# A change to a kernel

A Trainium2 kernel in raw Bass. Each change is traced through the code before it is run; then its result is given, and at the end why.

## The inputs

The reference program's inputs, by name, type and shape:

~~~text
x: float32 [16, 64, 256]
ctx_512: float32 [16, 64, 64]
L0_xattn_Wq: float32 [2048, 256]
L0_xattn_w_kc_q: float32 [16, 128, 192]
L0_xattn_w_kc_kv: float32 [16, 128, 64]
L0_xattn_W_qr: float32 [16, 192, 64]
L0_xattn_W_kr: float32 [16, 64, 64]
L0_xattn_Wo: float32 [256, 2048]
L0_ffn_router_w: float32 [16, 256]
L0_ffn_expert_bias: float32 [16]
L0_ffn_gate_proj: float32 [16, 256, 224]
L0_ffn_up_proj: float32 [16, 256, 224]
L0_ffn_down_proj: float32 [16, 224, 256]
~~~

## The kernel

This version passes the check below. Parts that the changes do not touch are left out, as marked.

~~~python
from contextlib import ExitStack
import numpy as np
# ... lines 3 to 8 stand in the diff
AX = mybir.AxisListType
P = 128
B, S, D = 16, 64, 256
L, DC = 64, 64
H, K, CQ, R = 16, 128, 192, 64
E, F, TOPK = 16, 224, 4
T = B * S // P
IC = D // P
# ... lines 17 to 24 stand in the diff
        def sem(name):
            return es.enter_context(nc.semaphore(name))
        X = sb("X", [P, T, D])
# ... lines 28 to 41 stand in the diff
        KCB = WORK[0:CQ - P, H * K:].rearrange("p (h k) -> p h k", h=H)
        STAGE = sb("STAGE", [P, 2 * H * D])
        WQ = STAGE[:, 0:H * D].rearrange("p (h i) -> p h i", h=H)
        WO = STAGE[:, H * D:].rearrange("p (h i) -> p h i", h=H)
        WD = STAGE[0:FH, :].rearrange("p (e c i) -> p e c i", e=E, c=2)
        KCKV = sb("KCKV", [P, H, DC])
# ... lines 48 to 56 stand in the diff
        MX = sb("MX", [P, 2, NP])
        SM = sb("SM", [P, 2, NP])
        RI = sb("RI", [P, 2, NP])
# ... lines 60 to 62 left out
        RSTD = sb("RSTD", [P, T])
        ST62 = sb("ST62", [P, 6])
        MV2 = sb("MV2", [P, 2])
# ... lines 66 to 78 stand in the diff
        I4F = sb("I4F", [P, TOPK])
        D4 = sb("D4", [P, TOPK])
# ... lines 81 to 89 stand in the diff
        ACT_T = CA[0:FH, :, :].rearrange("p h d -> p (h d)")[:, 0:4 * P].rearrange("p (b c n) -> p b c n", b=2, c=2)
        bank = [es.enter_context(nc.psum_tensor(f"bank{i}", [P, 512], F32)) for i in range(8)]
        ld = {n: sem(f"ld_{n}") for n in ("x", "kv", "const", "qr", "kc0", "kc1", "wq0", "wq1", "kckv", "wo0", "wo1",
                                          "router", "wgu", "wd")}
        absorb_done = sem("absorb_done")
        setup = sem("setup")
        ln_stats, ln_aggr, ln_eps, ln_rstd, ln_done = (sem(n) for n in ("ln_stats", "ln_aggr", "ln_eps", "ln_rstd", "ln_done"))
        ropa, ropb, ropc = sem("rope_cos"), sem("rope_sin"), sem("rope_done")
        xt_done, xt_evac = sem("xt_done"), sem("xt_evac")
        kvt_done, kvt_evac = sem("kvt_done"), sem("kvt_evac")
        c_done, c_evac = sem("c_done"), sem("c_evac")
        ek_done, ek_evac = sem("ek_done"), sem("ek_evac")
        m_done, m_evac = sem("m_done"), sem("m_evac")
        n_done, n_evac = sem("n_done"), sem("n_evac")
        g_done, g_evac_a, g_evac_v = sem("g_done"), sem("g_evac_act"), sem("g_evac_dve")
        s_done, max_done, sub_done, exp_done = sem("s_done"), sem("max_done"), sem("sub_done"), sem("exp_done")
        sum_done, rcp_done, norm_done = sem("sum_done"), sem("rcp_done"), sem("norm_done")
        pt_done, pt_evac = sem("pt_done"), sem("pt_evac")
        bd_ready = sem("bd_ready")
# ... lines 109 to 128 stand in the diff
                h = slice(8 * g, 8 * g + 8)
                sp.dma_start(KCA[:, h, :], kcqT_a[:, h, :]).then_inc(ld[f"kc{g}"], 16)
                sp.dma_start(KCB[:, h, :], kcqT_b[:, h, :]).then_inc(ld[f"kc{g}"], 16)
            for g in range(2):
                sp.dma_start(WQ[:, 8 * g:8 * g + 8, :], wq[:, 8 * g:8 * g + 8, :]).then_inc(ld[f"wq{g}"], 16)
            sp.dma_start(KCKV[:, :, :], kckv).then_inc(ld["kckv"], 16)
            for g in range(2):
# ... lines 136 to 156 stand in the diff
                gp.tensor_tensor(KT1[:, :, lo:lo + hd], KVD[:, :, src:src + hd],
                                 RS[:, lo:lo + hd].unsqueeze(1).to_broadcast([P, B, hd]), ALU.mult).then_inc(ropa, 1)
            gp.tensor_tensor(KR[:, :, :], KVD[:, :, :], RC[:, :].unsqueeze(1).to_broadcast([P, B, DC]),
                             ALU.mult).then_inc(ropa, 1)
            gp.wait_ge(ropa, 3)
            gp.tensor_tensor(KR[:, :, :], KR[:, :, :], KT1[:, :, :], ALU.add).then_inc(ropc, 1)
            gp.wait_ge(setup, 2)
# ... lines 164 to 169 stand in the diff
                gp.tensor_tensor(BD[:, :, :].rearrange("p b (c d) -> p b c d", c=2),
# ... lines 171 to 179 stand in the diff
            tile(0, first=True)
# ... lines 181 to 189 stand in the diff
                return act.activation(dst, src, ACT.Copy)
            for q in range(4):
                act.wait_ge(xt_done, q + 1)
                evac(XNT[:, :, 2 * q * P:(2 * q + 2) * P],
                     bank[q][:, :].rearrange("p (c n) -> p c n", c=IC)).then_inc(xt_evac, 1)
            for q in range(2):
                act.wait_ge(kvt_done, q + 1)
                evac(KVT[:, 8 * q:8 * q + 8, :],
                     bank[4 + q][:, :].rearrange("p (b l) -> p b l", b=8)).then_inc(kvt_evac, 1)
            for g in range(2):
                h = slice(8 * g, 8 * g + 8)
                act.wait_ge(c_done, g + 1)
                evac(CA[:, h, :], bank[g][:, :].rearrange("p (h d) -> p h d", h=8)).then_inc(c_evac, 1)
                evac(CB[:, h, :], bank[2 + g][0:CQ - P, :].rearrange("p (h d) -> p h d", h=8)).then_inc(c_evac, 1)
            for g in range(2):
                act.wait_ge(ek_done, g + 1)
                evac(EK[:, 8 * g:8 * g + 8, :],
                     bank[4 + g][:, :].rearrange("p (h d) -> p h d", h=8)).then_inc(ek_evac, 1)
            for g in range(4):
                act.wait_ge(m_done, g + 1)
                evac(M[:, :, 4 * g:4 * g + 4, :],
                     bank[6 + g % 2][:, :].rearrange("p (c h d) -> p c h d", c=IC, h=4)).then_inc(m_evac, 1)
# ... lines 212 to 218 stand in the diff
                    act.wait_ge(s_done, 2 * t)
                evac(GD[0:64, 4 * g:4 * g + 4, :, 0:64],
                     bank[g][0:64, :].rearrange("p (q b s) -> p q b s", q=4, b=2)).then_inc(g_evac_a, 1)
            def exp(t, b):
                act.wait_ge(sub_done, 2 * t + b + 1)
                act.activation(PR[:, b, :, :], PR[:, b, :, :], ACT.Exp).then_inc(exp_done, 1)
            def pt(t, b, first=False):
                act.wait_ge(pt_done, 2 * t + b + 1)
                if not first:
                    act.wait_ge(ctx_done, 2 * t + b - 1)
                evac(PT[:, b, :], bank[2 + b][:, :]).then_inc(pt_evac, 1)
# ... lines 230 to 236 stand in the diff
                act.wait_ge(rt, 6 * t + 2)
                act.activation(D4[:, :], D4[:, :], ACT.Exp, accum_out=S4[:, :]).then_inc(top_exp, 1)
            def tile(t, first=False, second=False, last=False):
                exp(t, 0)
                exp(t, 1)
                pt(t, 0, first)
                if not last:
                    g_half(t + 1, 0)
                pt(t, 1, first)
                if not last:
                    g_half(t + 1, 1)
                if not first:
                    xt2(t - 1, second)
                    top(t - 1)
# ... lines 251 to 253 left out
            tile(1, second=True)
            with act.Fori(2, T - 1) as t:
                tile(t)
# ... lines 257 to 279 stand in the diff
            for t in range(T):
                dve.bn_stats(ST6[:, t, :], X[:, t, :]).then_inc(ln_stats, 1)
# ... lines 282 to 285 left out
            dve.tensor_scalar(VE[:, :], MV[:, :, 1], EPS, None, ALU.add).then_inc(ln_eps, 1)
            dve.wait_ge(ln_rstd, 1)
# ... lines 288 to 294 stand in the diff
                    dve.wait_ge(s_done, 2 * t)
                dve.tensor_copy(GD[64:128, 4 * g:4 * g + 4, :, 64:128],
                                bank[g][64:128, :].rearrange("p (q b s) -> p q b s", q=4, b=2)).then_inc(g_evac_v, 1)
            def scores(t, b, first=False):
# ... lines 299 to 301 left out
                dve.tensor_reduce(MX[:, b, :], sc, AX.X, ALU.max).then_inc(max_done, 1)
# ... lines 303 to 305 left out
                dve.tensor_tensor(PR[:, b, :, :], sc, MX[:, b, :].unsqueeze(2).to_broadcast([P, NP, L]),
                                  ALU.subtract).then_inc(sub_done, 1)
            def norm(t, b):
                u = 2 * t + b
                dve.wait_ge(exp_done, u + 1)
                dve.tensor_reduce(SM[:, b, :], PR[:, b, :, :], AX.X, ALU.add).then_inc(sum_done, 1)
# ... lines 312 to 314 left out
                dve.tensor_tensor(PR[:, b, :, :], PR[:, b, :, :], RI[:, b, :].unsqueeze(2).to_broadcast([P, NP, L]),
                                  ALU.mult).then_inc(norm_done, 1)
            def latent(t, b, first=False):
                dve.wait_ge(ctx_done, 2 * t + b + 1)
                if not first:
                    dve.wait_ge(out_done, t)
# ... lines 321 to 327 stand in the diff
                xt = X[:, bass.ds(t, 1), :].rearrange("p a i -> p (a i)")
                dve.tensor_tensor(xt, bank[5][:, 0:D], xt, ALU.add).then_inc(x1_done, 1)
                wait_alone(x1_done, t + 1)
# ... lines 331 to 334 left out
                dve.tensor_scalar(VE2[:, :], MV2[:, 1:2], EPS, None, ALU.add).then_inc(l2_eps, 1)
            def norm2(t, first=False):
# ... lines 337 to 348 stand in the diff
                dve.tensor_scalar(D4[:, :], M8[:, 0:TOPK], M8[:, 0:1], None, ALU.subtract).then_inc(rt, 1)
                dve.max_index(I8[:, :], M8[:, :], LG[:, :]).then_inc(rt, 1)
# ... lines 351 to 370 stand in the diff
                    residual(t - 1)
                norm(t, 0)
                norm(t, 1)
                if not first:
                    norm2(t - 1, second)
                if not last:
                    g_half(t + 1, 0)
# ... lines 378 to 423 stand in the diff
            for g in range(2):
                pe.wait_ge(xt_evac, 4)
# ... lines 426 to 429 left out
                last.then_inc(c_done, 1)
# ... lines 431 to 488 left out
                last.then_inc(s_done, 1)
            def transposed(t, b):
# ... lines 491 to 497 stand in the diff
                pe.wait_ge(bd_ready, t + 1)
                if not first or b:
                    pe.wait_ge(ctx_evac, 2 * t + b)
                pe.matmul(bank[4][:, :], BD[:, b, :], PT[:, b, :], start=True, stop=True).then_inc(ctx_done, 1)
# ... lines 502 to 508 stand in the diff
            def route(t, first=False):
                pe.wait_ge(l2_done, t + 1)
# ... lines 511 to 527 stand in the diff
                    project(t - 1, second)
                transposed(t, 0)
                if not last:
                    queries(t + 1, 0)
                attend(t, 0, first)
                transposed(t, 1)
                if not first:
                    route(t - 1, second)
                if not last:
# ... lines 537 to 591 stand in the diff
    from concourse.bass_utils import run_bass_kernel_spmd
    a = {k: np.asarray(v) for k, v in inputs.items()}
# ... lines 594 to 597 left out
    inv = (np.float32(1.0) / np.float32(10000.0) ** (np.arange(0, DC, 2, dtype=np.float32) / np.float32(DC))).astype(np.float32)
    ang = np.arange(L, dtype=np.float32)[:, None] * inv[None, :]
# ... lines 600 to 611 stand in the diff
        "kcqT_b": w("w_kc_q").transpose(2, 0, 1)[P:],
        "wq": w("Wq").reshape(H, K, D).transpose(1, 0, 2),
        "kckv": w("w_kc_kv").transpose(1, 0, 2),
        "woT": w("Wo").reshape(D, H, K).transpose(2, 1, 0),
        "rwT": f("router_w").reshape(E, IC, P).transpose(2, 1, 0),
# ... lines 617 to 630 stand in the diff
~~~

## The check

Each version is built for the chip and then run in the instruction-level simulator with its race detector on. The run must end, and the outputs must be finite and agree with the reference within bounds. A version can fail by a data race, a semaphore race, a deadlock, NaN or inf, wrong values, a read of memory that it has not written, or a refusal by the build. The simulator fills memory that was never written with NaN and refuses most reads of bytes that still belong to an earlier tile.

## Change 1, to the kernel above

~~~diff
--- before.py
+++ after.py
@@ -3,6 +3,8 @@
 import concourse.bass as bass
 from concourse import mybir
 F32 = mybir.dt.float32
+F16 = mybir.dt.float16
+I32 = mybir.dt.int32
 U32 = mybir.dt.uint32
 ALU = mybir.AluOpType
 ACT = mybir.ActivationFunctionType
@@ -17,8 +19,14 @@
 FH = F // 2
 NP = H // 2
 EPS = 1e-5
-def build(nc, x, ctxd, rope_c, rope_s, wqrT, wkrT, kcqT_a, kcqT_b, wq, kckv, woT,
-          rwT, bias, wgu, wd, ident, half, iota, out):
+XR = D + E
+NT = (B * S * TOPK - E) // P + E
+UN = 4
+NG = -(-NT // UN)
+NOWHERE = 8192
+C_IDN, C_ROPE_C, C_ROPE_S, C_HALF, C_IOTA, C_STEP, C_BELOW, C_G, C_TRI, C_END = (
+    int(v) for v in np.cumsum([0, P, DC, DC, 2, P, T, E * E, 1, P]))
+def build(nc, x, ctxd, const, wqrT, wkrT, kcqT_a, kcqT_b, wq, kckv, woT, rwT, bias, wgu, wd, out):
     with ExitStack() as es:
         def sb(name, shape, dt=F32):
             return es.enter_context(nc.sbuf_tensor(name, shape, dt))
@@ -28,14 +36,20 @@
         XN = sb("XN", [P, T, D])
         XNT = sb("XNT", [P, IC, T * P])
         KVD = sb("KVD", [P, B, DC])
-        RC = sb("RC", [P, DC])
-        RS = sb("RS", [P, DC])
-        HALF = sb("HALF", [P, 2])
+        CN = sb("CN", [P, C_END])
+        IDN = CN[:, C_IDN:C_IDN + P]
+        RC = CN[:, C_ROPE_C:C_ROPE_C + DC]
+        RS = CN[:, C_ROPE_S:C_ROPE_S + DC]
+        HALF = CN[:, C_HALF:C_HALF + 2]
+        IOTA = CN[:, C_IOTA:C_IOTA + E]
+        STEP = CN[:, C_STEP:C_STEP + T]
+        BELOW = CN[:, C_BELOW:C_BELOW + E * E].rearrange("p (e f) -> p e f", e=E)
+        GCOL = CN[:, C_G:C_G + 1]
         KR = sb("KR", [P, B, DC])
-        KT1 = sb("KT1", [P, B, DC])
         KVT = sb("KVT", [P, B, L])
         BD = sb("BD", [P, 2, P])
-        WQR = sb("WQR", [R, H, CQ])
+        QREG = sb("QREG", [P, H * CQ])
+        WQR = QREG[0:R, :].rearrange("p (h q) -> p h q", h=H)
         WKR = sb("WKR", [R, H, DC])
         WORK = sb("WORK", [P, 2 * H * K])
         KCA = WORK[:, 0:H * K].rearrange("p (h k) -> p h k", h=H)
@@ -48,9 +62,10 @@
         CA = sb("CA", [P, H, DC])
         CB = sb("CB", [CQ - P, H, DC])
         EK = sb("EK", [P, H, DC])
+        KT1 = EK
         M = sb("M", [P, IC, H, DC])
         N = sb("N", [P, NP, D])
-        GD = sb("GD", [P, NP, 2, P])
+        GD = QREG[:, 0:NP * 2 * P].rearrange("p (q b n) -> p q b n", q=NP, b=2)
         PR = WORK[:, 0:1024].rearrange("p (b q l) -> p b q l", b=2, q=NP)
         PT = WORK[:, 1024:2048].rearrange("p (b n) -> p b n", b=2)
         CT = WORK[:, 2048:3072].rearrange("p (q n) -> p q n", q=NP)
@@ -66,13 +81,11 @@
         VE2 = sb("VE2", [P, 1])
         RSTD2 = sb("RSTD2", [P, 1])
         MH = sb("MH", [P, 1])
-        XN2 = sb("XN2", [P, D])
-        XN2T = XN[:, :, :].rearrange("p t i -> p (t i)").rearrange("p (c n) -> p c n", c=IC)
+        XE = sb("XE", [P, XR])
+        XN2 = XE[:, 0:D]
         XN2C = sb("XN2C", [P, IC, P])
         RW = sb("RW", [P, IC, E])
         BI = sb("BI", [P, E])
-        IDN = sb("IDN", [P, P])
-        IOTA = sb("IOTA", [P, E])
         LG = sb("LG", [P, E])
         M8 = sb("M8", [P, 8])
         I8 = sb("I8", [P, 8], U32)
@@ -81,9 +94,38 @@
         W4 = sb("W4", [P, TOPK])
         S4 = sb("S4", [P, 1])
         R4 = sb("R4", [P, 1])
-        OH = sb("OH", [P, E, TOPK])
-        OW = sb("OW", [P, E, TOPK])
-        WT = sb("WT", [P, T, E])
+        OH = sb("OH", [P, TOPK, E])
+        OW = sb("OW", [P, TOPK, E])
+        MT = sb("MT", [P, E], F16)
+        IOTAH = sb("IOTAH", [P, P], F16)
+        TRI = sb("TRI", [P, P], F16)
+        ONES = sb("ONES", [P, P], F16)
+        RUN = sb("RUN", [P, E])
+        RK = sb("RK", [P, E])
+        RK4 = sb("RK4", [P, TOPK])
+        RI4 = sb("RI4", [P, TOPK], I32)
+        J4 = sb("J4", [P, TOPK], I32)
+        S4I = sb("S4I", [P, TOPK], I32)
+        S4F = sb("S4F", [P, TOPK])
+        EJ4 = sb("EJ4", [P, TOPK])
+        TOK = sb("TOK", [P, 1])
+        OHS = sb("OHS", [P, TOPK, P], F16)
+        VEJ = sb("VEJ", [P, TOPK, P], F16)
+        CMP = sb("CMP", [P, E, T])
+        TE = sb("TE", [P, E])
+        CUM = sb("CUM", [P, E, E])
+        CI = sb("CI", [P, E])
+        FL = sb("FL", [P, 2, E])
+        EG = sb("EG", [P, 4])
+        TAB = sb("TAB", [1, 2, P], I32)
+        INVF = sb("INVF", [P, P + 1])
+        INVZ = sb("INVZ", [P, P + 1])
+        SLOT = sb("SLOT", [P, P + 1, 2], U32)
+        IDX = sb("IDX", [P, UN, 2], U32)
+        XG = XN[:, 0:5, :].rearrange("p t i -> p (t i)")[:, 0:UN * XR].rearrange("p (u i) -> p u i", u=UN)
+        XGT = XN[:, 5:7, :].rearrange("p t (c n) -> p t c n", c=IC)
+        YW = sb("YW", [P, 2, D])
+        ZERO = sb("ZERO", [P, D])
         WGU = sb("WGU", [P, E, IC, 2 * F])
         SG = WORK[:, 3072:3072 + 2 * F].rearrange("p (b f) -> p b f", b=2)
         AC = WORK[:, 3584:3584 + 2 * F].rearrange("p (b f) -> p b f", b=2)
@@ -109,20 +151,27 @@
         ctx_done, ctx_evac = sem("ctx_done"), sem("ctx_evac")
         out_done, x1_done = sem("out_done"), sem("x1_done")
         l2_stats, l2_aggr, l2_eps, l2_rstd, l2_done = (sem(n) for n in ("l2_stats", "l2_aggr", "l2_eps", "l2_rstd", "l2_done"))
-        xt2_done, xt2_evac, xt2_kept = sem("xt2_done"), sem("xt2_evac"), sem("xt2_kept")
+        xt2_done, xt2_evac = sem("xt2_done"), sem("xt2_evac")
+        ej_done, tok_done, rk_read = sem("ej_done"), sem("tok_done"), sem("rk_read")
         lg_done, lg_read, rt = sem("lg_done"), sem("lg_read"), sem("router_step")
         top_exp, xtra, wt_done = sem("top_exp"), sem("weights_step"), sem("weights_done")
+        casts, mt_done, rk_done, rk = sem("casts"), sem("mt_done"), sem("rk_done"), sem("rank_step")
+        ohs_done, inv_done, tb, tab_done, tab_ready = sem("ohs_done"), sem("inv_done"), sem("table_step"), sem("tab_done"), sem("tab_ready")
+        slots_ready, row_stored, x1_stored, zeroed = sem("slots_ready"), sem("row_stored"), sem("x1_stored"), sem("zeroed")
+        idx_ready, gathered = sem("idx_ready"), [sem(f"gathered{k}") for k in range(UN)]
+        xg_done, xg_evac = sem("xg_done"), sem("xg_evac")
+        scaled, added, merged = sem("scaled"), [sem("added_even"), sem("added_odd")], sem("merged")
         gu_done, silu_done, act_done = sem("gu_done"), sem("silu_done"), sem("act_done")
         at_done, at_evac = sem("at_done"), sem("at_evac")
-        y_done, y_added = sem("y_done"), sem("y_added")
-        stored = sem("stored")
+        y_done = sem("y_done")
+        rows = nc.dram_tensor("rows", (B * S, XR), F32, kind="Internal").ap()
+        odd = nc.dram_tensor("odd", (B * S, D), F32, kind="Internal").ap()
         block = es.enter_context(nc.Block())
         @block.sync
         def _(sp):
             sp.dma_start(X[:, :, :], x).then_inc(ld["x"], 16)
             sp.dma_start(KVD[:, :, :], ctxd).then_inc(ld["kv"], 16)
-            for dst, src in ((RC, rope_c), (RS, rope_s), (IDN, ident), (HALF, half)):
-                sp.dma_start(dst[:, :], src).then_inc(ld["const"], 16)
+            sp.dma_start(CN[:, :], const).then_inc(ld["const"], 16)
             sp.dma_start(WQR[:, :, :], wqrT).then_inc(ld["qr"], 16)
             sp.dma_start(WKR[:, :, :], wkrT).then_inc(ld["qr"], 16)
             for g in range(2):
@@ -136,21 +185,25 @@
                 sp.dma_start(WO[:, 8 * g:8 * g + 8, :], woT[:, 8 * g:8 * g + 8, :]).then_inc(ld[f"wo{g}"], 16)
             for dst, src in ((RW, rwT),):
                 sp.dma_start(dst[:, :, :], src).then_inc(ld["router"], 16)
-            for dst, src in ((BI, bias), (IOTA, iota)):
-                sp.dma_start(dst[:, :], src).then_inc(ld["router"], 16)
+            sp.dma_start(BI[:, :], bias).then_inc(ld["router"], 16)
             sp.dma_start(WGU[:, :, :, :], wgu).then_inc(ld["wgu"], 16)
             sp.wait_ge(m_done, 4)
             sp.wait_ge(n_done, 4)
             sp.dma_start(WD, wd).then_inc(ld["wd"], 16)
-            sp.wait_ge(y_added, E * T)
-            sp.dma_start(out, X[:, :, :]).then_inc(stored, 16)
-            sp.wait_ge(stored, 16)
+            sp.wait_ge(setup, 3)
+            sp.dma_start(odd.rearrange("(t p) i -> p t i", p=P), ZERO[:, :].unsqueeze(1).to_broadcast([P, T, D])).then_inc(zeroed, 16)
+            with sp.Fori(0, T) as t:
+                sp.wait_ge(x1_done, t + 1)
+                sp.dma_start(out[bass.ts(t, P), :], X[:, bass.ds(t, 1), :].rearrange("p a i -> p (a i)")).then_inc(x1_stored, 16)
+                sp.wait_ge(wt_done, t + 1)
+                sp.wait_ge(l2_done, t + 1)
+                sp.dma_start(rows[bass.ts(t, P), :], XE[:, :]).then_inc(row_stored, 16)
         @block.gpsimd
         def _(gp):
             gp.memset(MH[:, :], -0.5).then_inc(setup, 1)
-            gp.memset(GD[:, :, :, :], 0.0).then_inc(setup, 1)
+            gp.memset(ZERO[:, :], 0.0).then_inc(setup, 1)
             gp.wait_ge(ld["kv"], 16)
-            gp.wait_ge(ld["const"], 64)
+            gp.wait_ge(ld["const"], 16)
             hd = DC // 2
             for lo in (0, hd):
                 src = hd - lo
@@ -164,6 +217,8 @@
             gp.wait_ge(ln_eps, 1)
             gp.tensor_tensor(RSTD[:, :], VE[:, :], MH[:, :].to_broadcast([P, T]), ALU.pow).then_inc(ln_rstd, 1)
             gp.wait_ge(ropc, 1)
+            gp.wait_ge(c_done, 2)
+            gp.memset(GD[:, :, :, :], 0.0).then_inc(setup, 1)
             def tile(t, first=False):
                 if not first:
                     gp.wait_ge(ctx_done, 2 * t)
@@ -171,9 +226,6 @@
                                  KR[:, bass.ds(2 * t, 2), :].unsqueeze(2).to_broadcast([P, 2, 2, DC]),
                                  HALF[:, :].unsqueeze(1).unsqueeze(3).to_broadcast([P, 2, 2, DC]),
                                  ALU.mult).then_inc(bd_ready, 1)
-            def keep(t):
-                gp.wait_ge(xt2_evac, t + 1)
-                gp.tensor_copy(XN2T[:, :, bass.ts(t, P)], XN2C[:, :, :]).then_inc(xt2_kept, 1)
             def rstd2(t):
                 gp.wait_ge(l2_eps, t + 1)
                 gp.tensor_tensor(RSTD2[:, :], VE2[:, :], MH[:, :], ALU.pow).then_inc(l2_rstd, 1)
@@ -181,9 +233,40 @@
             with gp.Fori(1, T) as t:
                 tile(t)
                 rstd2(t - 1)
-                keep(t - 1)
             rstd2(T - 1)
-            keep(T - 1)
+            gp.wait_ge(row_stored, 16 * T)
+            gp.wait_ge(x1_stored, 16 * T)
+            gp.wait_ge(zeroed, 16)
+            def gather(n, k):
+                gp.wait_ge(zeroed, 16)
+                gp.wait_ge(idx_ready, n)
+                gp.indirect_dma_start(out=XG[:, k, :], out_offset=None, in_=rows,
+                                      in_offset=bass.IndirectOffsetOnAxis(ap=IDX[:, k, 0:1], axis=0)).then_inc(gathered[k], 16)
+            def add(g, n, k, first=False):
+                gp.wait_ge(zeroed, 16)
+                gp.wait_ge(scaled, g + 1)
+                if not first:
+                    gp.wait_ge(added[k % 2], n)
+                gp.indirect_dma_start(out=out if k % 2 == 0 else odd,
+                                      out_offset=bass.IndirectOffsetOnAxis(ap=IDX[:, k, 1:2], axis=0),
+                                      in_=YW[:, k % 2, :], in_offset=None, bounds_check=B * S - 1, oob_is_err=False,
+                                      compute_op=ALU.add).then_inc(added[k % 2], 16)
+            for k in range(UN - 1):
+                gather(k + 1, k)
+            def body(q, first=False, last=False):
+                for k in range(UN):
+                    if k == 0 or not last:
+                        gather(UN * q + k + UN, (k + UN - 1) % UN)
+                    add(UN * q + k, 32 * q + 16 * (k // 2), k, first and k < 2)
+            body(0, first=True)
+            with gp.Fori(1, NG - 1) as q:
+                body(q)
+            body(NG - 1, last=True)
+            for k in range(2):
+                gp.wait_ge(added[k], 16 * NG * UN // 2)
+            gp.dma_start(out.rearrange("(t p) i -> p t i", p=P), odd.rearrange("(t p) i -> p t i", p=P),
+                         accum_op=ALU.add).then_inc(merged, 16)
+            gp.wait_ge(merged, 16)
         @block.scalar
         def _(act):
             def evac(dst, src):
@@ -212,7 +295,7 @@
             for j in range(4):
                 act.wait_ge(n_done, j + 1)
                 evac(N[:, 2 * j:2 * j + 2, :], bank[j][:, :].rearrange("p (h o) -> p h o", h=2)).then_inc(n_evac, 1)
-            act.wait_ge(setup, 2)
+            act.wait_ge(setup, 3)
             def g_half(t, g, first=False):
                 act.wait_ge(g_done, 2 * t + g + 1)
                 if not first:
@@ -230,7 +313,6 @@
             def xt2(t, first=False):
                 act.wait_ge(xt2_done, t + 1)
                 if not first:
-                    act.wait_ge(xt2_kept, t)
                     act.wait_ge(lg_done, t)
                 evac(XN2C[:, :, :], bank[6][:, 0:IC * P].rearrange("p (c n) -> p c n", c=IC)).then_inc(xt2_evac, 1)
             def top(t):
@@ -257,23 +339,45 @@
             tile(T - 1, last=True)
             xt2(T - 1)
             top(T - 1)
-            def expert(e, first=False):
-                for t in range(T + 1):
-                    if t < T:
-                        act.wait_ge(gu_done, T * e + t + 1)
-                        if not first or t >= 2:
-                            act.wait_ge(act_done, T * e + t - 1)
-                        act.activation(SG[:, t % 2, :], bank[t % 2][:, 0:F], ACT.Silu).then_inc(silu_done, 1)
-                    if t > 0:
-                        u = t - 1
-                        act.wait_ge(at_done, T * e + u + 1)
-                        if not first or u >= 2:
-                            act.wait_ge(y_done, T * e + u - 1)
-                        evac(ACT_T[:, u % 2, :, :],
-                             bank[2 + u % 2][0:FH, 0:2 * P].rearrange("p (c n) -> p c n", c=2)).then_inc(at_evac, 1)
-            expert(0, True)
-            with act.Fori(1, E) as e:
-                expert(e)
+            act.wait_ge(tab_ready, 1)
+            act.wait_ge(slots_ready, 1)
+            def index(col, k):
+                act.activation(IDX[:, k, :], SLOT[:, bass.ds(col, 1), :].rearrange("p a i -> p (a i)"), ACT.Copy).then_inc(idx_ready, 1)
+            def column(g):
+                return act.value_load(TAB[0:1, 1:2, bass.ds(g, 1)].rearrange("p a b -> p (a b)"), min_val=0, max_val=P)
+            for k in range(UN - 1):
+                index(column(k), k)
+            def rows_t(g, k, n, first=False):
+                act.wait_ge(xg_done, g + 1)
+                if not first or k >= 2:
+                    act.wait_ge(gu_done, g - 1)
+                evac(XGT[:, k % 2, :, :], bank[k % 2][:, 0:IC * P].rearrange("p (c n) -> p c n", c=IC)).then_inc(xg_evac, 1)
+            def silu(g, k, first=False):
+                act.wait_ge(gu_done, g + 1)
+                if not first or k >= 2:
+                    act.wait_ge(act_done, g - 1)
+                act.activation(SG[:, k % 2, :], bank[2 + k % 2][:, 0:F], ACT.Silu).then_inc(silu_done, 1)
+            def act_t(g, k, first=False):
+                act.wait_ge(at_done, g + 1)
+                if not first or k >= 2:
+                    act.wait_ge(y_done, g - 1)
+                evac(ACT_T[:, k % 2, :, :], bank[4 + k % 2][0:FH, 0:2 * P].rearrange("p (c n) -> p c n", c=2)).then_inc(at_evac, 1)
+            def body(q, first=False, last=False):
+                for k in range(UN):
+                    g = UN * q + k
+                    if k == 0 or not last:
+                        m = (k + UN - 1) % UN
+                        col = column(g + UN - 1)
+                        if not first or k > 0:
+                            act.wait_ge(added[m % 2], 32 * q + 16 * ((k + 1) // 2))
+                        index(col, m)
+                    rows_t(g, k, 0, first)
+                    silu(g, k, first)
+                    act_t(g, k, first)
+            body(0, first=True)
+            with act.Fori(1, NG - 1) as q:
+                body(q)
+            body(NG - 1, last=True)
         @block.vector
         def _(dve):
             dve.wait_ge(ld["x"], 16)
@@ -288,7 +392,7 @@
             for t in range(T):
                 dve.tensor_scalar(XN[:, t, :], X[:, t, :], MV[:, t, 0:1], RSTD[:, t:t + 1],
                                   ALU.subtract, ALU.mult).then_inc(ln_done, 1)
-            dve.wait_ge(setup, 2)
+            dve.wait_ge(setup, 3)
             def g_half(t, g, first=False):
                 dve.wait_ge(g_done, 2 * t + g + 1)
                 if not first:
@@ -321,7 +425,7 @@
                 dve.tensor_copy(CT[:, :, 64 * b:64 * b + 64],
                                 bank[4][:, :].rearrange("p (q s) -> p q s", q=NP)).then_inc(ctx_evac, 1)
             def wait_alone(s, n):
-                dve.wait_ge(setup, 2)
+                dve.wait_ge(setup, 3)
                 dve.wait_ge(s, n)
             def residual(t):
                 dve.wait_ge(out_done, t + 1)
@@ -337,12 +441,13 @@
                 dve.wait_ge(l2_rstd, t + 1)
                 if not first:
                     dve.wait_ge(xt2_done, t)
+                    dve.wait_ge(row_stored, 16 * t)
                 xt = X[:, bass.ds(t, 1), :].rearrange("p a i -> p (a i)")
                 dve.tensor_scalar(XN2[:, :], xt, MV2[:, 0:1], RSTD2[:, :], ALU.subtract, ALU.mult).then_inc(l2_done, 1)
             def router(t):
                 r = 6 * t
                 dve.wait_ge(lg_done, t + 1)
-                dve.tensor_tensor(LG[:, :], bank[7][:, 0:E], BI[:, :], ALU.add).then_inc(lg_read, 1)
+                dve.tensor_tensor(LG[:, :], bank[5][:, 0:E], BI[:, :], ALU.add).then_inc(lg_read, 1)
                 wait_alone(lg_read, t + 1)
                 dve.max(M8[:, :], LG[:, :]).then_inc(rt, 1)
                 dve.wait_ge(rt, r + 1)
@@ -351,20 +456,51 @@
                 dve.wait_ge(rt, r + 3)
                 dve.tensor_copy(I4F[:, :], I8[:, 0:TOPK]).then_inc(rt, 1)
                 dve.wait_ge(rt, r + 4)
-                dve.tensor_tensor(OH[:, :, :], IOTA[:, :].unsqueeze(2).to_broadcast([P, E, TOPK]),
-                                  I4F[:, :].unsqueeze(1).to_broadcast([P, E, TOPK]), ALU.is_equal).then_inc(rt, 1)
+                dve.tensor_tensor(OH[:, :, :], IOTA.unsqueeze(1).to_broadcast([P, TOPK, E]),
+                                  I4F[:, :].unsqueeze(2).to_broadcast([P, TOPK, E]), ALU.is_equal).then_inc(rt, 1)
+                dve.wait_ge(rt, r + 5)
+                with nc.allow_low_precision(reason="a sum of at most one 1 is exact"):
+                    dve.tensor_reduce(MT[:, :], OH[:, :, :].rearrange("p k e -> p e k"), AX.X, ALU.add).then_inc(mt_done, 1)
                 dve.wait_ge(top_exp, t + 1)
                 dve.reciprocal(R4[:, :], S4[:, :]).then_inc(rt, 1)
                 dve.wait_ge(rt, r + 6)
                 dve.tensor_scalar(W4[:, :], D4[:, :], R4[:, :], None, ALU.mult).then_inc(xtra, 1)
                 dve.wait_ge(xtra, 2 * t + 1)
-                dve.tensor_tensor(OW[:, :, :], OH[:, :, :], W4[:, :].unsqueeze(1).to_broadcast([P, E, TOPK]),
+                dve.tensor_tensor(OW[:, :, :], OH[:, :, :], W4[:, :].unsqueeze(2).to_broadcast([P, TOPK, E]),
                                   ALU.mult).then_inc(xtra, 1)
                 dve.wait_ge(xtra, 2 * t + 2)
-                dve.tensor_reduce(WT[:, bass.ds(t, 1), :].rearrange("p a e -> p (a e)"), OW[:, :, :], AX.X,
-                                  ALU.add).then_inc(wt_done, 1)
+                dve.tensor_reduce(XE[:, D:XR], OW[:, :, :].rearrange("p k e -> p e k"), AX.X, ALU.add).then_inc(wt_done, 1)
                 dve.wait_ge(wt_done, t + 1)
-            def tile(t, first=False, second=False, last=False):
+            def rank(t, first=False):
+                r = 7 * t
+                dve.wait_ge(rk_done, t + 1)
+                dve.tensor_tensor(RK[:, :], bank[5][:, 256:256 + E], RUN[:, :], ALU.add).then_inc(rk, 1)
+                dve.wait_ge(rk, r + 1)
+                dve.tensor_tensor(RUN[:, :], bank[5][:, 256 + E:256 + 2 * E], RUN[:, :], ALU.add).then_inc(rk_read, 1)
+                dve.tensor_tensor(OW[:, :, :], OH[:, :, :], RK[:, :].unsqueeze(1).to_broadcast([P, TOPK, E]),
+                                  ALU.mult).then_inc(rk, 1)
+                dve.wait_ge(rk, r + 2)
+                dve.tensor_reduce(RK4[:, :], OW[:, :, :], AX.X, ALU.add).then_inc(rk, 1)
+                dve.wait_ge(rk, r + 3)
+                dve.tensor_copy(RI4[:, :], RK4[:, :]).then_inc(rk, 1)
+                dve.wait_ge(rk, r + 4)
+                dve.tensor_scalar(J4[:, :], RI4[:, :], 7, None, ALU.arith_shift_right).then_inc(rk, 1)
+                dve.tensor_scalar(S4I[:, :], RI4[:, :], P - 1, None, ALU.bitwise_and).then_inc(rk, 1)
+                dve.wait_ge(rk, r + 6)
+                dve.tensor_copy(S4F[:, :], S4I[:, :]).then_inc(rk, 1)
+                dve.scalar_tensor_tensor(EJ4[:, :], I4F[:, :], float(T), J4[:, :], ALU.mult, ALU.add).then_inc(ej_done, 1)
+                dve.wait_ge(rk, r + 7)
+                if not first:
+                    dve.wait_ge(inv_done, t)
+                for k in range(TOPK):
+                    dve.tensor_scalar(OHS[:, k, :], IOTAH[:, :], S4F[:, k:k + 1], None, ALU.is_equal).then_inc(ohs_done, 1)
+                dve.wait_ge(ej_done, t + 1)
+                for k in range(TOPK):
+                    dve.tensor_scalar(VEJ[:, k, :], IOTAH[:, :], EJ4[:, k:k + 1], TOK[:, :],
+                                      ALU.is_equal, ALU.mult).then_inc(ohs_done, 1)
+                dve.wait_ge(ohs_done, 8 * t + 8)
+                dve.tensor_scalar(TOK[:, :], TOK[:, :], float(P), None, ALU.add).then_inc(tok_done, 1)
+            def tile(t, first=False, second=False, last=False, third=False):
                 scores(t, 0, first)
                 scores(t, 1, first)
                 if not first:
@@ -378,46 +514,86 @@
                 latent(t, 0, first)
                 if not last:
                     g_half(t + 1, 1)
+                if not (first or second):
+                    rank(t - 2, third)
                 if not first:
                     router(t - 1)
                 latent(t, 1, first)
-            dve.wait_ge(ld["router"], 48)
+            dve.tensor_copy(IOTAH[:, :], CN[:, C_IOTA:C_IOTA + P]).then_inc(casts, 1)
+            dve.tensor_copy(TRI[:, :], CN[:, C_TRI:C_TRI + P]).then_inc(casts, 1)
+            dve.memset(ONES[:, :], 1.0).then_inc(casts, 1)
+            dve.memset(RUN[:, :], 0.0).then_inc(casts, 1)
+            dve.memset(INVF[:, P:P + 1], 0.0).then_inc(casts, 1)
+            dve.tensor_scalar(TOK[:, :], GCOL, 1.0, None, ALU.add).then_inc(casts, 1)
+            dve.wait_ge(casts, 6)
+            dve.wait_ge(ld["router"], 32)
             g_half(0, 0, True)
             g_half(0, 1, True)
             tile(0, first=True)
             tile(1, second=True)
-            with dve.Fori(2, T - 1) as t:
+            tile(2, third=True)
+            with dve.Fori(3, T - 1) as t:
                 tile(t)
             tile(T - 1, last=True)
             residual(T - 1)
             norm2(T - 1)
+            rank(T - 2)
             router(T - 1)
-            def expert(e, first=False):
-                for t in range(T + 2):
-                    if t < T:
-                        dve.wait_ge(silu_done, T * e + t + 1)
-                        if not first or t >= 2:
-                            dve.wait_ge(at_done, T * e + t - 1)
-                        dve.tensor_tensor(AC[:, t % 2, :], SG[:, t % 2, :], bank[t % 2][:, F:2 * F], ALU.mult).then_inc(act_done, 1)
-                    if t > 1:
-                        u = t - 2
-                        dve.wait_ge(y_done, T * e + u + 1)
-                        if not first:
-                            dve.wait_ge(y_added, T * (e - 1) + u + 1)
-                        dve.scalar_tensor_tensor(X[:, u, :], bank[4 + u % 2][:, 0:D],
-                                                 WT[:, u, bass.ds(e, 1)] if not first else WT[:, u, 0:1],
-                                                 X[:, u, :], ALU.mult, ALU.add).then_inc(y_added, 1)
-            expert(0, True)
-            with dve.Fori(1, E) as e:
-                expert(e)
+            rank(T - 1)
+            dve.wait_ge(rk_read, T)
+            steps = [0]
+            def table(ins):
+                steps[0] += 1
+                ins.then_inc(tb, 1)
+                dve.wait_ge(tb, steps[0])
+            table(dve.tensor_tensor(CMP[:, :, :], RUN[:, :].unsqueeze(2).to_broadcast([P, E, T]),
+                                    STEP.unsqueeze(1).to_broadcast([P, E, T]), ALU.is_gt))
+            table(dve.tensor_reduce(TE[:, :], CMP[:, :, :], AX.X, ALU.add))
+            table(dve.tensor_tensor(CUM[:, :, :], TE[:, :].unsqueeze(1).to_broadcast([P, E, E]), BELOW, ALU.mult))
+            table(dve.tensor_reduce(CI[:, :], CUM[:, :, :], AX.X, ALU.add))
+            table(dve.tensor_tensor(CI[:, :], CI[:, :], TE[:, :], ALU.add))
+            table(dve.tensor_scalar(FL[:, 0, :], CI[:, :], GCOL, None, ALU.is_le))
+            table(dve.tensor_tensor(FL[:, 1, :], FL[:, 0, :], TE[:, :], ALU.mult))
+            table(dve.tensor_reduce(EG[:, 0:2], FL[:, :, :], AX.X, ALU.add))
+            table(dve.scalar_tensor_tensor(EG[:, 2:3], EG[:, 0:1], float(T), EG[:, 1:2], ALU.mult, ALU.subtract))
+            table(dve.tensor_scalar(EG[:, 3:4], EG[:, 2:3], GCOL, float(P), ALU.add, ALU.min))
+            table(dve.tensor_scalar(EG[:, 2:3], EG[:, 0:1], float(E - 1), None, ALU.min))
+            dve.wait_ge(tab_done, 1)
+            dve.tensor_copy(TAB[:, :, :], bank[6][0:1, 0:2 * P].rearrange("p (a n) -> p a n", a=2)).then_inc(tab_ready, 1)
+            dve.wait_ge(inv_done, T)
+            table(dve.tensor_copy(INVF[:, 0:P], bank[7][:, 0:P]))
+            table(dve.tensor_scalar(INVZ[:, :], INVF[:, :], 0.0, float(NOWHERE), ALU.is_equal, ALU.mult))
+            table(dve.tensor_scalar(SLOT[:, :, 0], INVF[:, :], -1.0, 0.0, ALU.add, ALU.max))
+            dve.scalar_tensor_tensor(SLOT[:, :, 1], INVF[:, :], -1.0, INVZ[:, :], ALU.add, ALU.add).then_inc(slots_ready, 1)
+            def product(g, k, first=False):
+                dve.wait_ge(silu_done, g + 1)
+                if not first or k >= 2:
+                    dve.wait_ge(at_done, g - 1)
+                dve.tensor_tensor(AC[:, k % 2, :], SG[:, k % 2, :], bank[2 + k % 2][:, F:2 * F], ALU.mult).then_inc(act_done, 1)
+            def weigh(g, k, n, first=False):
+                e = dve.value_load(TAB[0:1, 0:1, bass.ds(g, 1)].rearrange("p a b -> p (a b)"), min_val=0, max_val=E - 1)
+                dve.wait_ge(y_done, g + 1)
+                if not first:
+                    dve.wait_ge(added[k % 2], n)
+                dve.tensor_scalar(YW[:, k % 2, :], bank[6 + k % 2][:, 0:D], XG[:, k, bass.ds(D + e, 1)], None, ALU.mult).then_inc(scaled, 1)
+            def body(q, first=False, last=False):
+                for k in range(UN):
+                    g = UN * q + k
+                    product(g, k, first)
+                    weigh(g, k, 32 * q + 16 * (k // 2), first and k < 2)
+            dve.wait_ge(tab_ready, 1)
+            body(0, first=True)
+            with dve.Fori(1, NG - 1) as q:
+                body(q)
+            body(NG - 1, last=True)
         @block.tensor
         def _(pe):
-            pe.wait_ge(ld["const"], 64)
+            pe.wait_ge(ld["const"], 16)
             for t in range(T):
                 pe.wait_ge(ln_done, t + 1)
                 for c in range(IC):
                     last = pe.transpose(bank[t // 2][:, c * 2 * P + (t % 2) * P:c * 2 * P + (t % 2 + 1) * P],
-                                        XN[:, t, c * P:(c + 1) * P], IDN[:, :])
+                                        XN[:, t, c * P:(c + 1) * P], IDN)
                 if t % 2:
                     last.then_inc(xt_done, 1)
             pe.wait_ge(ld["qr"], 32)
@@ -491,7 +667,7 @@
                 pe.wait_ge(norm_done, 2 * t + b + 1)
                 for j in range(4):
                     last = pe.transpose(bank[2 + b][:, j * P:(j + 1) * P],
-                                        PR[:, b, 2 * j:2 * j + 2, :].rearrange("p q l -> p (q l)"), IDN[:, :])
+                                        PR[:, b, 2 * j:2 * j + 2, :].rearrange("p q l -> p (q l)"), IDN)
                 last.then_inc(pt_done, 1)
             def attend(t, b, first=False):
                 pe.wait_ge(pt_evac, 2 * t + b + 1)
@@ -502,7 +678,7 @@
             def project(t, first=False):
                 pe.wait_ge(ctx_evac, 2 * t + 2)
                 if not first:
-                    pe.wait_ge(x1_done, t)
+                    pe.wait_ge(rk_read, t)
                 for q in range(NP):
                     last = pe.matmul(bank[5][:, 0:D], CT[:, q, :], N[:, q, :], start=(q == 0), stop=(q == NP - 1))
                 last.then_inc(out_done, 1)
@@ -511,17 +687,27 @@
                 if not first:
                     pe.wait_ge(xt2_evac, t)
                 for c in range(IC):
-                    last = pe.transpose(bank[6][:, c * P:(c + 1) * P], XN2[:, c * P:(c + 1) * P], IDN[:, :])
+                    last = pe.transpose(bank[6][:, c * P:(c + 1) * P], XN2[:, c * P:(c + 1) * P], IDN)
                 last.then_inc(xt2_done, 1)
             def logits(t, first=False):
                 pe.wait_ge(xt2_evac, t + 1)
                 if not first:
                     pe.wait_ge(lg_read, t)
                 for c in range(IC):
-                    last = pe.matmul(bank[7][:, 0:E], XN2C[:, c, :], RW[:, c, :],
+                    last = pe.matmul(bank[5][:, 0:E], XN2C[:, c, :], RW[:, c, :],
                                      start=(c == 0), stop=(c == IC - 1))
                 last.then_inc(lg_done, 1)
-            def tile(t, first=False, second=False, last=False):
+            def ranks(t):
+                pe.wait_ge(mt_done, t + 1)
+                pe.matmul(bank[5][:, 256:256 + E], TRI[:, :], MT[:, :], start=True, stop=True)
+                pe.matmul(bank[5][:, 256 + E:256 + 2 * E], ONES[:, :], MT[:, :], start=True, stop=True).then_inc(rk_done, 1)
+            def invert(t, first=False, last=False):
+                pe.wait_ge(ohs_done, 8 * t + 8)
+                for k in range(TOPK):
+                    m = pe.matmul(bank[7][:, 0:P], OHS[:, k, :], VEJ[:, k, :], start=(first and k == 0),
+                                  stop=(last and k == TOPK - 1))
+                m.then_inc(inv_done, 1)
+            def tile(t, first=False, second=False, last=False, third=False):
                 scores(t, 0, first)
                 scores(t, 1, first)
                 if not first:
@@ -537,55 +723,79 @@
                     queries(t + 1, 1)
                 if not first:
                     logits(t - 1, second)
+                if not (first or second):
+                    invert(t - 2, third)
                 attend(t, 1, first)
+                if not first:
+                    ranks(t - 1)
             pe.wait_ge(m_evac, 4)
             pe.wait_ge(n_evac, 4)
-            pe.wait_ge(ld["router"], 48)
+            pe.wait_ge(ld["router"], 32)
             queries(0, 0, True)
             queries(0, 1, True)
             tile(0, first=True)
             tile(1, second=True)
-            with pe.Fori(2, T - 1) as t:
+            tile(2, third=True)
+            with pe.Fori(3, T - 1) as t:
                 tile(t)
             tile(T - 1, last=True)
             project(T - 1)
             route(T - 1)
             logits(T - 1)
+            invert(T - 2)
+            ranks(T - 1)
+            invert(T - 1, last=True)
+            pe.wait_ge(tb, 11)
+            pe.matmul(bank[6][0:1, 0:P], EG[:, 2:3], IDN, start=True, stop=True)
+            pe.matmul(bank[6][0:1, P:2 * P], EG[:, 3:4], IDN, start=True, stop=True).then_inc(tab_done, 1)
+            pe.wait_ge(tab_ready, 1)
             pe.wait_ge(ld["wgu"], 16)
             pe.wait_ge(ld["wd"], 16)
-            pe.wait_ge(xt2_kept, T)
-            def expert(e, first=False):
-                for t in range(T + 2):
-                    if t < T:
-                        if not first or t >= 2:
-                            pe.wait_ge(act_done, T * e + t - 1)
-                        for c in range(IC):
-                            w = WGU[:, 0, c, :] if first else WGU[:, bass.ds(e, 1), c, :].rearrange("p a f -> p (a f)")
-                            last = pe.matmul(bank[t % 2][:, 0:2 * F], XN2T[:, c, t * P:(t + 1) * P], w,
-                                             start=(c == 0), stop=(c == IC - 1))
-                        last.then_inc(gu_done, 1)
-                    if 1 <= t <= T:
-                        u = t - 1
-                        pe.wait_ge(act_done, T * e + u + 1)
-                        if not first or u >= 2:
-                            pe.wait_ge(at_evac, T * e + u - 1)
-                        for c in range(2):
-                            last = pe.transpose(bank[2 + u % 2][0:FH, c * P:(c + 1) * P],
-                                                AC[:, u % 2, c * FH:(c + 1) * FH], IDN[:, :])
-                        last.then_inc(at_done, 1)
-                    if t > 1:
-                        u = t - 2
-                        pe.wait_ge(at_evac, T * e + u + 1)
-                        if not first or u >= 2:
-                            pe.wait_ge(y_added, T * e + u - 1)
-                        for c in range(2):
-                            w = WD[:, 0, c, :] if first else WD[:, bass.ds(e, 1), c, :].rearrange("p a f -> p (a f)")
-                            last = pe.matmul(bank[4 + u % 2][:, 0:D], ACT_T[:, u % 2, c, :], w,
-                                             start=(c == 0), stop=(c == 1))
-                        last.then_inc(y_done, 1)
-            expert(0, True)
-            with pe.Fori(1, E) as e:
-                expert(e)
+            def turn(g, k, n, first=False):
+                pe.wait_ge(gathered[k], n)
+                if not first or k >= 2:
+                    pe.wait_ge(xg_evac, g - 1)
+                for c in range(IC):
+                    last = pe.transpose(bank[k % 2][:, c * P:(c + 1) * P], XG[:, k, c * P:(c + 1) * P], IDN)
+                last.then_inc(xg_done, 1)
+            def gate_up(g, k, e, first=False):
+                pe.wait_ge(xg_evac, g + 1)
+                if not first or k >= 2:
+                    pe.wait_ge(act_done, g - 1)
+                for c in range(IC):
+                    last = pe.matmul(bank[2 + k % 2][:, 0:2 * F], XGT[:, k % 2, c, :],
+                                     WGU[:, bass.ds(e, 1), c, :].rearrange("p a f -> p (a f)"),
+                                     start=(c == 0), stop=(c == IC - 1))
+                last.then_inc(gu_done, 1)
+            def turn_act(g, k, first=False):
+                pe.wait_ge(act_done, g + 1)
+                if not first or k >= 2:
+                    pe.wait_ge(at_evac, g - 1)
+                for c in range(2):
+                    last = pe.transpose(bank[4 + k % 2][0:FH, c * P:(c + 1) * P], AC[:, k % 2, c * FH:(c + 1) * FH], IDN)
+                last.then_inc(at_done, 1)
+            def down(g, k, e, first=False):
+                pe.wait_ge(at_evac, g + 1)
+                if not first or k >= 2:
+                    pe.wait_ge(scaled, g - 1)
+                for c in range(2):
+                    last = pe.matmul(bank[6 + k % 2][:, 0:D], ACT_T[:, k % 2, c, :],
+                                     WD[:, bass.ds(e, 1), c, :].rearrange("p a f -> p (a f)"),
+                                     start=(c == 0), stop=(c == 1))
+                last.then_inc(y_done, 1)
+            def body(q, first=False, last=False):
+                es_ = [pe.value_load(TAB[0:1, 0:1, bass.ds(UN * q + k, 1)].rearrange("p a b -> p (a b)"), min_val=0, max_val=E - 1)
+                       for k in range(UN)]
+                for k in range(UN):
+                    g = UN * q + k
+                    turn(g, k, 16 * q + 16, first)
+                    gate_up(g, k, es_[k], first)
+                    turn_act(g, k, first)
+                    down(g, k, es_[k], first)
+            body(0, first=True)
+            with pe.Fori(1, NG - 1) as q:
+                body(q)
+            body(NG - 1, last=True)
 _OUT = ((B, S, D), "float32")
 def kernel(**inputs):
     import concourse.bacc as bacc
@@ -600,12 +810,19 @@
     cos = np.repeat(np.cos(ang), 2, axis=-1).astype(np.float32)
     sin = np.repeat(np.sin(ang), 2, axis=-1).astype(np.float32)
     sin[:, :DC // 2] *= -1.0
+    below = np.tril(np.ones((E, E), np.float32), -1)
+    ahead = np.triu(np.ones((P, P), np.float32), 1)
+    const = np.concatenate([np.eye(P, dtype=np.float32), np.concatenate([cos, cos]), np.concatenate([sin, sin]),
+                            np.repeat(np.eye(2, dtype=np.float32), P // 2, axis=0),
+                            np.tile(np.arange(P, dtype=np.float32), (P, 1)),
+                            np.tile(np.arange(T, dtype=np.float32) * P, (P, 1)),
+                            np.tile(below.reshape(1, E * E), (P, 1)),
+                            np.arange(P, dtype=np.float32).reshape(P, 1), ahead], axis=1)
     kvd = a["ctx_512"].transpose(1, 0, 2)
     arrays = {
         "x": a["x"].reshape(T, P, D).transpose(1, 0, 2),
         "ctxd": np.concatenate([kvd, kvd], axis=0),
-        "rope_c": np.concatenate([cos, cos], axis=0),
-        "rope_s": np.concatenate([sin, sin], axis=0),
+        "const": const,
         "wqrT": w("W_qr").transpose(2, 0, 1),
         "wkrT": w("W_kr").transpose(2, 0, 1),
         "kcqT_a": w("w_kc_q").transpose(2, 0, 1)[:P],
@@ -617,14 +834,11 @@
         "bias": np.concatenate([f("expert_bias").reshape(1, E)] * P, axis=0),
         "wgu": np.concatenate([f("gate_proj"), f("up_proj")], axis=2).reshape(E, IC, P, 2 * F).transpose(2, 0, 1, 3),
         "wd": f("down_proj").reshape(E, 2, FH, D).transpose(2, 0, 1, 3),
-        "ident": np.eye(P, dtype=np.float32),
-        "half": np.repeat(np.eye(2, dtype=np.float32), P // 2, axis=0),
-        "iota": np.concatenate([np.arange(E, dtype=np.float32).reshape(1, E)] * P, axis=0),
     }
     arrays = {k: np.ascontiguousarray(v) for k, v in arrays.items()}
     nc = bacc.Bacc("TRN2", target_bir_lowering=False, num_devices=1)
     args = [nc.dram_tensor(k, v.shape, mybir.dt.from_np(v.dtype), kind="ExternalInput").ap() for k, v in arrays.items()]
-    res = nc.dram_tensor("out", (P, T, D), F32, kind="ExternalOutput").ap()
+    res = nc.dram_tensor("out", (B * S, D), F32, kind="ExternalOutput").ap()
     build(nc, *args, res)
     r = run_bass_kernel_spmd(nc, [arrays], core_ids=[0])
-    return r.results[0]["out"].transpose(1, 0, 2).reshape(B, S, D)
+    return r.results[0]["out"].reshape(B, S, D)
~~~

### Trace

1. The diff, hunk by hunk.
 - Header: F16, I32; XR = 272, NT = 4080//128 + 16 = 47, UN = 4, NG = 12, NOWHERE = 8192, offsets into one constant tile.
 - SBUF: `CN` replaces RC, RS, HALF, IDN, IOTA; `QREG` holds WQR, then GD; KT1 aliases EK; XE holds XN2 and the weights; rank, table, slot and gather tiles are new; XG, XGT lie over XN.
 - Semaphores for ranks, tables, gathers, adds; DRAM tensors `rows`, `odd`.
 - SP: one constant load; zero `odd`; loop storing X to `out` and XE to `rows`.
 - GpSimd: GD memset after `c_done`; gathers, scatter-adds, final merge.
 - ScalarE: index copies and a loop over 48 expert tiles.
 - VectorE: `norm2` waits on `row_stored`; logits read moves to bank 5; `rank` added; tables; product and weigh.
 - TensorE: `project` now waits on `rk_read`; logits in bank 5; `ranks` in bank 5 columns 256:288; `invert` in bank 7; new expert loop.
 - Host: packs `const`; new output layout.

2. Constant tile. The cumulative sums give IDN 0, ROPE_C 128, ROPE_S 192, HALF 256, IOTA 258, STEP 386, BELOW 394, G 650, TRI 651, END 779. The host concatenates widths 128, 64, 64, 2, 128, 8, 256, 1, 128, which is 779 in the same order. One DMA raises `ld["const"]` to 16, and the shown waiters on GpSimd and TensorE use 16. VectorE reads CN after `dve.wait_ge(setup, 3)`, whose third increment is issued by GpSimd after its own constant wait. These agree.

3. Space. Large tiles: X, XN, XNT 24576; KVD, KR, KVT 12288; CN 3116; BD 1024; QREG 12288; WKR 4096; WORK 16384; STAGE 32768; KCKV, CA, CB, EK 16384; M, N 16384; WGU 57344; sum 196652 bytes. New and medium tiles (XE 1088, XN2C 1024, RW and BI 192, OH and OW 512, the fp16 tiles 800, RUN and RK 128, OHS and VEJ 2048, CMP, TE, CUM, CI, FL 1792, TAB 1024, INVF and INVZ 1032, SLOT 1032, IDX 32, YW 2048, ZERO 1024) add 13776. The remaining small ones add about 860, with lines 60 to 62 unseen. The total is near 211290 against about 208 KiB usable (the Trainium skill's SBUF page). It fits narrowly, short of coarse padding.

4. Aliased GD. Does the memset overwrite WQR while it is read? `gp.wait_ge(c_done, 2)` precedes it, and the c products are the users of WQR by shape. The memset raises `setup` to 3; `c_done` needs `xt_evac`, which needs `ln_done`, issued by VectorE before it waits on `setup`. That chain ends without a cycle. KT1 over EK: the EK evacuation follows the `kvt_done` waits on ScalarE; whether those transposes wait on `ropc` stands in lines left out.

5. XE reuse. `norm2(t)` waits `row_stored` 16*t, so rows of tile t-1 are stored before XN2 is rewritten, and `router(t)`, which rewrites the weights, comes later on VectorE. The store of tile t-1 needs `wt_done` t from `router(t-1)`, one tile back. No cycle there.

6. Bank 5 now carries the projection, the logits and the ranks. The question is whether each PE write is held until VectorE has read the earlier contents. `project(t)` has
 `if not first: pe.wait_ge(rk_read, t)`
 in place of the wait on `x1_done`. `rk_read` is raised only in `rank(t)`, by the RUN add. So `project(j)` is held until `rank(j-1)` has read bank 5. As protection this is strong: `rank(j-1)` follows `router(j-1)` and `residual(j-1)` on VectorE. It also has to be reachable.

7. Where does VectorE issue `rank`? In `tile(t)`: `scores`, `scores`, `residual(t - 1)`, `norm`, `norm`, `norm2(t - 1)`, g_half, `latent(t, 0)`, g_half, then `if not (first or second): rank(t - 2, third)`, then `router(t - 1)`. `residual(t)` opens with `dve.wait_ge(out_done, t + 1)`.

8. First trips by hand.
 - tile(0): TensorE runs no `project`; VectorE runs no `residual` and no `rank`.
 - tile(1, second=True): TensorE runs `project(0, True)`, with no `rk_read` wait; `out_done` becomes 1. VectorE passes `residual(0)` at `out_done` 1, later runs `router(0)`; `rank(t - 2)` is skipped since `second` is true. TensorE ends the tile with `ranks(0)`, raising `rk_done` to 1. `rk_read` is still 0.
 - tile(2, third=True): TensorE issues scores, then `project(1, second)` with `second` False, so it waits `rk_read` >= 1. VectorE issues scores, then `residual(1)`, which waits `out_done` >= 2.
 `out_done` reaches 2 only through the last matmul of `project(1)`. `rk_read` reaches 1 only through `rank(0)`, which in VectorE's stream stands after `residual(1)` in this same tile.

9. Can anything break that loop? The Trainium skill's PSUM page says the VectorE queue is strict FIFO, and matmuls start and complete in program order, so neither stream can pass its wait. Raw semaphores are written by hand here, so no scheduler moves `rank(0)` earlier. The only increment of `rk_read` is the one in `rank`, and the only increment of `out_done` in the printed lines is in `project`. Nothing before `residual(1)` in VectorE's tile(2) raises either. The cycle is closed on every schedule. In a middle trip t = 5 it would have the same form: `project(4)` needs `rk_read` 4 from `rank(3)`, placed after `residual(4)`, which needs `out_done` 5.

10. Remaining places, briefly. The tail has `residual(T - 1)` before `rank(T - 2)` on VectorE and `project(T - 1)` waiting `rk_read` 7, which is the same cycle. Column padding: `column` may return 128, where INVF is 0, so SLOT is row 0 and 8191, above the bound of 1023, and the add is dropped. `added` waits of 32*q + 16*(k//2) match two adds per parity per trip. The adds into `out` and `odd` each wait for the previous add of the same parity. These all come after the point of step 8 and are not reached.

11. Weighing. The space margin in step 3 and the unseen `ropc` line in step 4 are only possible faults. The cycle between `pe.wait_ge(rk_read, t)` in `project(1)` and `dve.wait_ge(out_done, t + 1)` in `residual(1)` is certain and falls at the third tile. The forecast is that TensorE and VectorE stop in tile(2), the other engines stall behind them, and the run is reported as a deadlock.

Verdict before the run: it deadlocks (chance of passing: 3 in 100).

### Result

The version deadlocked.

~~~text
DeadlockException: Deadlock detected!
simulate(): machine quiescent with 42 timeline(s) still parked — deadlock:
  core 0 I-138: parked on SemWait { wait: SyncWait { sync_type: semaphore, id: 155, ant_name: Some("l2_eps"), wait_mode: sem_ge_reg, wait_value: None, wait_reg: Some("Pool_Pool___fori_122_i_snap_125") }, receive_overhead_ns: 35 }
  core 0 I-2112: parked on SemWait { wait: SyncWait { sync_type: semaphore, id: 162, ant_name: Some("rk_read"), wait_mode: sem_ge_imm, wait_value: Some(1), wait_reg: None }, receive_overhead_ns: 29 }
  core 0 I-3056: parked on SemWait { wait: SyncWait { sync_type: semaphore, id: 152, ant_name: Some("x1_done"), wait_mode: sem_ge_reg, wait_value: None, wait_reg: Some("SP_tmp_79") }, receive_overhead_ns: 0 }
[cut]
~~~

## Trying a fix

Steps 8 to 10 found it: the message's `rk_read` wait for 1 is `project(1)`, held for `rank(0)`, which stands behind `residual(1)` and its `out_done` wait. A repair can read the ranks before `residual` and keep bank 5 protected, in the loop and tail.

~~~diff
--- before.py
+++ after.py
@@ -504,4 +504,6 @@
                 scores(t, 0, first)
                 scores(t, 1, first)
+                if not (first or second):
+                    rank(t - 2, third)
                 if not first:
                     residual(t - 1)
@@ -515,6 +517,4 @@
                 if not last:
                     g_half(t + 1, 1)
-                if not (first or second):
-                    rank(t - 2, third)
                 if not first:
                     router(t - 1)
@@ -536,7 +536,7 @@
                 tile(t)
             tile(T - 1, last=True)
+            rank(T - 2)
             residual(T - 1)
             norm2(T - 1)
-            rank(T - 2)
             router(T - 1)
             rank(T - 1)
~~~

`rank(t - 2)` needs only `ranks(t - 2)` and `invert(t - 3)`, both issued by TensorE in the tile before, so it can raise `rk_read` to t - 1 and release `project(t - 1)`. OH, OW and I4F are still rewritten only later by `router(t - 1)`. No count or tile size changes. The remaining risk is the expert loop, its gathers and scatter-adds, which the deadlock hid; its printed counts agree by hand. Chance of passing: 84 in 100.

The patched version passed the check.

The pass confirms that reading the ranks ahead of `residual` opens the cycle in the peeled tiles, the loop and the tail; no hunk was tested alone, and the patched version was not run on a chip. It cures the fault and keeps the `rk_read` wait. It gives up no overlap that change 1 allowed: the `rk_read` wait already asked for the RUN add of `rank(t - 2)` before `project(t - 1)`, and the steps of `rank(t - 2)` after that add may still run beside it. One sentence of the try is too narrow: `rank(t - 2)` itself also rewrites OW, which is safe because `router(t - 2)` ends with a wait on `wt_done`, after OW has been read. No other printed place needs mending.

## Why change 1 failed

Two in-order streams must not each put the increment that the other needs behind their own wait. The rule comes from the code and from in-order queues, as the Trainium skill's PSUM page says for VectorE. Before the change `project(t)` waited `x1_done`, which `residual(t - 1)` raised one tile earlier, and the logits were in bank 7. By the same queue order a chip would hang too (not run).

The trace in hindsight. The forecast was right. Steps 7 and 8 decided it, by running the first tiles by hand, and both hold. The recount agrees: 779 constant columns, 196652 + 13776 bytes, 47 expert tiles rounded up to 48 in 12 trips of 4, and `rk_read` 7 in the tail. Step 3 left the space margin open and step 4 left the order of KT1 over EK to unseen lines. The patched version touches neither and passed the build and the race detector, so both held under this check. The expert loop, which step 10 read but the deadlock hid, passed too.

To carry over. When a wait is moved to a semaphore raised later in another engine's stream, run by hand the first tile that makes the wait, peeled or not, and check that the raising instruction does not stand behind a wait fed by the waiting instruction or by one queued behind it.
